# A change to a kernel

A Trainium2 kernel in raw Bass. Each change is traced through the code before it is run; then its result is given, and at the end why.

## The inputs

The reference program's inputs, by name, type and shape:

~~~text
x: float32 [6250, 96]
src: int32 [200000]
dst: int32 [200000]
edge_attr_32: float32 [200000, 32]
L0_gnn_W1: float32 [96, 96]
L0_gnn_b1: float32 [96]
L0_gnn_W2: float32 [96, 96]
L0_gnn_b2: float32 [96]
L0_gnn_ln_in_w: float32 [96]
L0_gnn_ln_in_b: float32 [96]
L0_gnn_ln_out_w: float32 [96]
L0_gnn_ln_out_b: float32 [96]
L1_gnn_W1: float32 [96, 96]
L1_gnn_b1: float32 [96]
L1_gnn_W2: float32 [96, 96]
L1_gnn_b2: float32 [96]
L1_gnn_gamma: float32 [96]
L1_gnn_beta: float32 [96]
L1_gnn_eps: float32 [1]
L2_gnn_W0: float32 [96, 96]
L2_gnn_b0: float32 [96]
L2_gnn_g0: float32 [96]
L2_gnn_be0: float32 [96]
L2_gnn_W1: float32 [96, 96]
L2_gnn_b1: float32 [96]
L2_gnn_g1: float32 [96]
L2_gnn_be1: float32 [96]
L3_gnn_W1_msg: float32 [96, 96]
L3_gnn_W1_edge: float32 [32, 96]
L3_gnn_W1_root: float32 [96, 96]
L3_gnn_b1: float32 [96]
L3_gnn_W2_msg: float32 [96, 96]
L3_gnn_W2_edge: float32 [32, 96]
L3_gnn_W2_root: float32 [96, 96]
L3_gnn_b2: float32 [96]
~~~

## The kernel

This version passes the check below. Parts that the changes do not touch are left out, as marked.

~~~python
from contextlib import ExitStack
import concourse.bass as bass
from concourse import mybir
P = 128
N = 6250
E = 200000
D = 96
DE = 32
NT = (N + P - 1) // P
GT = 4
NG = (NT + GT - 1) // GT
TT = NG * GT
TAIL = N - (NT - 1) * P
QUAD = 4 * P
CH = 16
HALF = CH * P
BODIES = (E + 2 * HALF - 1) // (2 * HALF)
HALVES = 2 * BODIES
EP = HALVES * HALF
SLOTS = 8
# ... lines 21 to 31 stand in the diff
        "L1_gnn_b1", "L1_gnn_b2", "L1_gnn_gamma", "L1_gnn_beta", "L2_gnn_b0", "L2_gnn_g0", "L2_gnn_be0",
        "L2_gnn_b1", "L2_gnn_g1", "L2_gnn_be1", "L3_gnn_b1", "L3_gnn_b2"]
# ... lines 34 to 36 left out
KINDS = [SUM, SUM, SUM, SUM, SUM, MAX, MAX]
def gnn_program(nc, a, out):
    with ExitStack() as ctx:
        def sb(name, shape, dt=F32):
            return ctx.enter_context(nc.sbuf_tensor(name, shape, dt))
        def ps(name, shape, dt=F32):
            return ctx.enter_context(nc.psum_tensor(name, shape, dt))
        def sem(name):
            return ctx.enter_context(nc.semaphore(name))
        table_d = nc.dram_tensor("table_scratch", (NT * P, D), F32, kind="Internal").ap()
# ... lines 47 to 52 stand in the diff
        V = sb("V", [P, TT, D])
        Z = sb("Z", [P, TT, D])
        rows = sb("rows", [P, len(ROWS), D])
        mats = sb("mats", [D, len(MATS), D])
        emats = sb("emats", [DE, 2, D])
        gin_eps = sb("gin_eps", [P, 1])
        iota_i = sb("iota_i", [P, P], I32)
        part_i = sb("part_i", [P, 1], I32)
        iota_f = sb("iota_f", [P, P])
        iota_b = sb("iota_b", [P, P], BF16)
        part_f = sb("part_f", [P, 1])
        ident = sb("ident", [P, P])
        upper = sb("upper", [P, P])
        ones = sb("ones", [P, P])
        real_row = sb("real_row", [P, 1])
        zero_b = sb("zero_b", [P, P], BF16)
        count = sb("count", [P, TT])
        upto = sb("upto", [P, TT])
        colsum = sb("colsum", [P, TT])
        has_edge = sb("has_edge", [P, TT])
        dinv = sb("dinv", [P, TT])
        last_row = sb("last_row", [P, TT], U32)
        last_a = sb("last_a", [P, TT], I32)
        last_b = sb("last_b", [P, TT], I32)
        mean = sb("mean", [P, TT])
        rstd = sb("rstd", [P, TT])
# ... lines 79 to 104 stand in the diff
        psM = ps("psM", [P, QUAD])
        psX = ps("psX", [P, QUAD])
# ... lines 107 to 110 left out
        s_iota = sem("iota_made")
# ... lines 112 to 118 left out
        s_cnt = sem("count_copied")
        s_pre = sem("prefix_done")
        s_v = sem("vector_chain")
        s_to_act = sem("vector_to_scalar")
# ... lines 123 to 141 stand in the diff
        s_yt = sem("linear_transpose_copied")
        s_lm = sem("linear_product_done")
        s_lo = sem("linear_product_copied")
        s_outr = sem("output_ready")
        s_out = sem("output_stored")
        def node(t):
            return t[:, 0:NT, :]
        def per_node(t):
            return t[:, 0:NT].unsqueeze(2).to_broadcast([P, NT, D])
        def per_feature(t):
            return t.unsqueeze(1).to_broadcast([P, NT, D])
# ... lines 153 to 156 left out
        LIN = [(U, "L0_gnn_W1", V), (U, "L0_gnn_W2", V), (U, "L1_gnn_W1", V), (U, "L1_gnn_W2", V),
               (H, "L2_gnn_W0", V), (H, "L2_gnn_W1", V), (H, "L3_gnn_W1_msg", V), (H, "L3_gnn_W1_root", V),
               (H, "L3_gnn_W2_msg", V), (H, "L3_gnn_W2_root", V)]
# ... lines 160 to 170 stand in the diff
                         ).then_inc(s_prev, 16)
            sp.dma_start(X[:, 0:NT - 1, :], a["x"][0:(NT - 1) * P, :].rearrange("(t p) d -> p t d", p=P)
                         ).then_inc(s_x, 16)
            sp.dma_start(X[0:TAIL, NT - 1, :], a["x"][(NT - 1) * P:N, :]).then_inc(s_x, 16)
            for i, name in enumerate(ROWS):
                sp.dma_start(rows[:, i, :], a[name].partition_broadcast(P)).then_inc(s_param, 16)
            for i, name in enumerate(MATS):
                sp.dma_start(mats[:, i, :], a[name]).then_inc(s_param, 16)
            for i, name in enumerate(EDGE_MATS):
                sp.dma_start(emats[:, i, :], a[name]).then_inc(s_param, 16)
            sp.dma_start(gin_eps[:, :], a["L1_gnn_eps"].partition_broadcast(P)).then_inc(s_param, 16)
# ... lines 182 to 207 stand in the diff
                         ).then_inc(s_out, 16)
            sp.dma_start(out[(NT - 1) * P:N, :], X[0:TAIL, NT - 1, :]).then_inc(s_out, 16)
            sp.wait_ge(s_out, 32)
        @block.gpsimd
# ... lines 212 to 239 stand in the diff
            pe.wait_ge(s_const, 1)
            hist = psX[:, 0:64]
            nc.tensor.matmul(hist, zero_b[:, :], zero_b[:, 0:64], start=True, stop=False)
            with pe.Fori(0, BODIES) as it:
                for h in range(2):
                    pe.wait_ge(s_hot, it * 2 + (h + 1))
                    for c in range(CH):
                        last = nc.tensor.matmul(hist, hot_lo[:, h, c, :], hot_hi[:, h, c, :], start=False, stop=False)
                    last.then_inc(s_hotu, 1)
            nc.tensor.matmul(hist, zero_b[:, :], zero_b[:, 0:64], start=False, stop=True).then_inc(s_hist, 1)
# ... lines 250 to 255 stand in the diff
                    pe.wait_ge(s_stage, g + (NG * j + 1))
                    pe.wait_ge(s_yt, g + (NG * j + 1))
                    for t in range(GT):
                        last = nc.tensor.transpose(psT[0:D, t * P:(t + 1) * P], stage[:, t, :], ident[:, :])
                    last.then_inc(s_lt, 1)
                    pe.wait_ge(s_yt, g + (NG * j + 2))
                    pe.wait_ge(s_lo, g + (NG * j + 1))
                    for t in range(GT):
                        last = nc.tensor.matmul(psM[:, t * D:(t + 1) * D], yT[:, t * P:(t + 1) * P], mat(w),
# ... lines 265 to 278 stand in the diff
                        if KINDS[k] == MAX:
                            last = nc.tensor.matmul(psF[b][0:D, c * P:(c + 1) * P], rows_in, ident[:, :],
# ... lines 281 to 295 stand in the diff
                        if s + 1 < SLOTS:
# ... lines 297 to 307 stand in the diff
                        nc.tensor.matmul(psX[:, i * D:(i + 1) * D], ones[:, :], bn_a[:, :], start=True, stop=True
# ... lines 309 to 318 stand in the diff
                act.wait_ge(s_to_act, handed[0])
                call().then_inc(s_from_act, 1)
            def square_and_root():
                from_vector(lambda: nc.scalar.activation(node(Z), node(Z), ACT.Square))
                from_vector(lambda: nc.scalar.activation(rstd[:, 0:NT], rstd[:, 0:NT], ACT.Sqrt))
            def linear(j):
                src, w, dst = LIN[j]
                act.wait_ge(s_lin, j + 1)
                with act.Fori(0, NG) as g:
                    act.wait_ge(s_lt, g + (NG * j + 1))
                    nc.scalar.copy(stage[:, :, :], src[:, bass.ds(g * GT, GT), :]).then_inc(s_stage, 1)
# ... lines 330 to 372 stand in the diff
            linear(6)
            conv(5)
            linear(7)
            linear(8)
            conv(6)
            linear(9)
        @block.vector
        def _(dve):
            chained, handed, to_pe = [0], [0], [0]
            V_ = nc.vector
            def link(ins):
                chained[0] += 1
                ins.then_inc(s_v, 1)
                dve.wait_ge(s_v, chained[0])
            def scalar_turn():
                handed[0] += 1
                dve.sem_inc(s_to_act, 1)
# ... lines 390 to 401 stand in the diff
            V_.tensor_scalar(ident[:, :], iota_f[:, :], part_f[:, 0:1], None, ALU.is_equal)
            V_.tensor_scalar(upper[:, :], iota_f[:, :], part_f[:, 0:1], None, ALU.is_ge)
            V_.tensor_scalar(real_row[:, :], part_f[:, :], float(TAIL), None, ALU.is_lt)
            V_.memset(hot_hi, 0.0).then_inc(s_const, 1)
# ... lines 406 to 411 stand in the diff
            link(V_.tensor_scalar(lo_i, dst_i, 7, None, ALU.logical_shift_right))
            link(V_.tensor_copy(hi_f, lo_i))
            with dve.Fori(0, BODIES) as it:
                for h in range(2):
                    dve.wait_ge(s_hotu, it * 2 + (h + 1))
                    for c in range(CH):
                        e = it * (2 * CH) + (h * CH + c)
                        V_.tensor_scalar(hot_lo[:, h, c, :], iota_b[:, :], lo_f[:, bass.ds(e, 1)], None, ALU.is_equal)
                        last = V_.tensor_scalar(hot_hi[:, h, c, 0:TT], iota_b[:, 0:TT], hi_f[:, bass.ds(e, 1)], None,
                                                ALU.is_equal)
                    last.then_inc(s_hot, 1)
            dve.wait_ge(s_hist, 1)
            V_.tensor_copy(count[:, :], psX[:, 0:TT]).then_inc(s_cnt, 1)
            dve.wait_ge(s_cnt, 1)
            V_.tensor_scalar(has_edge[:, :], count[:, :], 0.0, None, ALU.is_gt)
            link(V_.tensor_scalar(dinv[:, :], count[:, :], 1.0, None, ALU.add))
            scalar_turn()
# ... lines 429 to 437 stand in the diff
            link(V_.tensor_scalar(last_b[:, :], last_a[:, :], P - 1, 4, ALU.bitwise_and, ALU.logical_shift_left))
            V_.tensor_scalar(last_u, last_a[:, :], 7, CH - 1, ALU.logical_shift_right, ALU.bitwise_and)
            link(V_.tensor_scalar(last_a[:, :], last_a[:, :], 11, 11, ALU.logical_shift_right, ALU.logical_shift_left))
# ... lines 441 to 449 stand in the diff
                link(V_.tensor_reduce(mean[:, 0:NT], node(src), AX.X, ALU.add))
                link(V_.tensor_scalar(mean[:, 0:NT], mean[:, 0:NT], 1.0 / D, None, ALU.mult))
                link(V_.tensor_tensor(node(dst), node(src), per_node(mean), ALU.subtract))
                link(V_.tensor_copy(node(Z), node(dst)))
                scalar_turn()
                link(V_.tensor_reduce(rstd[:, 0:NT], node(Z), AX.X, ALU.add))
                link(V_.tensor_scalar(rstd[:, 0:NT], rstd[:, 0:NT], 1.0 / D, EPS, ALU.mult, ALU.add))
# ... lines 457 to 459 left out
                if w is not None:
                    link(V_.tensor_tensor(node(dst), node(dst), per_feature(row(w)), ALU.mult))
                    link(V_.tensor_tensor(node(dst), node(dst), per_feature(row(b)), ALU.add))
                if relu:
                    link(V_.tensor_scalar(node(dst), node(dst), 0.0, None, ALU.max))
            def linear(j):
                dve.sem_inc(s_lin, 1)
                with dve.Fori(0, NG) as g:
                    dve.wait_ge(s_lt, g + (NG * j + 2))
# ... lines 469 to 490 stand in the diff
                link(V_.tensor_tensor(node(dst), node(x), node(y), ALU.add))
            def add_row(t, name):
                link(V_.tensor_tensor(node(t), node(t), per_feature(row(name)), ALU.add))
# ... lines 494 to 500 stand in the diff
            layernorm(H, X, relu=True)
            layernorm(U, H, "L0_gnn_ln_in_w", "L0_gnn_ln_in_b")
            gcn(0, 0, "L0_gnn_b1")
            link(V_.tensor_scalar(node(U), node(U), 0.0, None, ALU.max))
            gcn(1, 1, "L0_gnn_b2")
# ... lines 506 to 512 stand in the diff
            link(V_.tensor_tensor(node(U), node(V), per_feature(row("L1_gnn_b1")), ALU.add))
            link(V_.tensor_scalar(node(U), node(U), 0.0, None, ALU.max))
            linear(3)
            add_row(V, "L1_gnn_b2")
            def clear_tail(t):
                link(V_.tensor_scalar(t[:, NT - 1, :], t[:, NT - 1, :], real_row[:, 0:1], None, ALU.mult))
            def feature_sums(t, i):
                link(V_.tensor_reduce(bn_a[:, :], node(t).rearrange("p t d -> p d t"), AX.X, ALU.add))
                dve.sem_inc(s_to_pe, 1)
# ... lines 522 to 554 left out
            V_.tensor_tensor(node(X), node(X), node(H), ALU.add).then_inc(s_outr, 1)
def kernel(**inputs):
# ... lines 557 to 559 left out
    src = np.pad(np.asarray(inputs["src"]), (0, EP - E))
    dst = np.pad(np.asarray(inputs["dst"]), (0, EP - E), constant_values=N)
    ea = np.pad(np.asarray(inputs["edge_attr_32"]), ((0, EP - E), (0, 0)))
# ... lines 563 to 568 stand in the diff
    aps = {}
    for name, v in arrays.items():
        dt = U32 if name == "src_chunks" else mybir.dt.from_np(v.dtype)
        aps[name] = nc.dram_tensor(f"in_{name}", v.shape, dt, kind="ExternalInput").ap()
    out = nc.dram_tensor("out_x", (N, D), F32, kind="ExternalOutput").ap()
    gnn_program(nc, aps, out)
    r = run_bass_kernel_spmd(nc, [{f"in_{k}": v for k, v in arrays.items()}], core_ids=[0])
    return r.results[0]["out_x"]
~~~

## The check

Each version is built for the chip and then run in the instruction-level simulator with its race detector on. The run must end, and the outputs must be finite and agree with the reference within bounds. A version can fail by a data race, a semaphore race, a deadlock, NaN or inf, wrong values, a read of memory that it has not written, or a refusal by the build. The simulator fills memory that was never written with NaN and refuses most reads of bytes that still belong to an earlier tile.

## Change 1, to the kernel above

~~~diff
--- before.py
+++ after.py
@@ -21,11 +21,21 @@
 EPS = 1e-5
 NEG = -3.38e38
 SUM, MAX = 0, 1
+W = 16
+WPT = P // W
+READ = 5
+KEYW = 1024
+ABLK = NT * P
+SPLIT = (NT + 1) // 2
+RING = 4
+PARTS = 3
+assert NT * W <= KEYW and NT % RING == 1
 ALU = mybir.AluOpType
 ACT = mybir.ActivationFunctionType
 AX = mybir.AxisListType
 F32 = mybir.dt.float32
 BF16 = mybir.dt.bfloat16
+F16 = mybir.dt.float16
 I32 = mybir.dt.int32
 U32 = mybir.dt.uint32
 ROWS = ["L0_gnn_ln_in_w", "L0_gnn_ln_in_b", "L0_gnn_b1", "L0_gnn_b2", "L0_gnn_ln_out_w", "L0_gnn_ln_out_b",
@@ -47,6 +57,8 @@
         scan_d = nc.dram_tensor("scan_scratch", (EP, D), F32, kind="Internal").ap()
         flag_d = [nc.dram_tensor(f"flag_scratch_{n}", (HALVES, HALF), BF16, kind="Internal").ap()
                   for n in ("sum", "max")]
+        keys_d = nc.dram_tensor("edge_keys_scratch", (EP, 2), F32, kind="Internal").ap()
+        adj_d = nc.dram_tensor("adjacency_scratch", (NT * P, ABLK), BF16, kind="Internal").ap()
         X = sb("X", [P, TT, D])
         H = sb("H", [P, TT, D])
         U = sb("U", [P, TT, D])
@@ -79,26 +91,67 @@
         bn_a = sb("bn_a", [P, D])
         bn_b = sb("bn_b", [P, D])
         bn_c = sb("bn_c", [P, D])
-        idx = sb("idx", [P, 2, CH], U32)
-        keep = sb("keep", [D, 2, HALF], BF16)
-        ea = sb("ea", [DE, 2, HALF])
-        ring = sb("ring", [P, SLOTS * 4, D])
-        scan = sb("scan", [D, 2, QUAD])
-        stored = sb("stored", [P, 2, CH, D])
+        window_of = sb("window_of", [P, P])
+        part_w = sb("part_w", [P, 1])
+        same_window = sb("same_window", [P, P])
+        before_i = sb("before_i", [P, TT], I32)
+        first_edge = sb("first_edge", [1, WPT * TT], I32)
+        real_count = sb("real_count", [P, TT])
+        excess = sb("excess", [P, 4])
+        excess_row = sb("excess_row", [1, P])
+        regular_f = sb("regular_f", [1, 1])
+        regular_i = sb("regular_i", [1, 1], I32)
         stage = sb("stage", [P, GT, D])
         yT = sb("yT", [D, GT * P])
+        region = sb("region", [P, (RING * ABLK + NT * PARTS * D) // 2])
+        used = [0]
+        def carve(parts, shape, dt=F32):
+            size = 1
+            for n in shape:
+                size *= n
+            words = size // (2 if dt == BF16 else 1)
+            piece = region[0:parts, used[0]:used[0] + words]
+            used[0] += words
+            if dt != F32:
+                piece = piece.bitcast(dt)
+            names = "abcd"[:len(shape)]
+            return piece.rearrange(f"p ({' '.join(names)}) -> p {' '.join(names)}",
+                                   **{n: v for n, v in zip(names[1:], shape[1:])})
+        adj = carve(P, [RING, NT, P], BF16)
+        parts = carve(P, [NT, PARTS, D], BF16)
+        used[0] = 0
+        idx = carve(P, [2, CH], U32)
+        keep = carve(D, [2, HALF], BF16)
+        ea = carve(DE, [2, HALF])
+        ring = carve(P, [SLOTS * 4, D])
+        scan = carve(D, [2, QUAD])
+        stored = carve(P, [2, CH, D])
+        used[0] = 0
+        hot_lo = carve(P, [2, CH, P], BF16)
+        hot_hi = carve(P, [2, CH, 64], BF16)
+        same = carve(HALVES, [HALF], BF16)
+        newseg = carve(HALVES, [HALF], BF16)
+        src_i = carve(HALVES, [HALF], I32)
+        key_i = carve(HALVES, [HALF], I32)
+        key_t = carve(HALVES, [HALF], I32)
+        set_up_end = used[0]
+        place_h = carve(P, [NT * W], BF16).bitcast(F16)
+        window_key = carve(P, [NT * WPT])
+        place_i = carve(P, [NT * W], I32)
+        window_key_i = carve(P, [NT * WPT], I32)
+        used[0] = 0
+        built = carve(P, [2, NT, P], BF16)
+        hot_src = carve(P, [2, READ, P], BF16)
+        hot_key = carve(P, [2, READ, NT * W], BF16)
+        keys = carve(P, [WPT, READ, 2])
+        assert used[0] <= set_up_end
         dst_i = H[:, :, :].rearrange("p t d -> p (t d)").bitcast(I32)[:, 0:HALVES * CH]
         lo_i = H[:, :, :].rearrange("p t d -> p (t d)").bitcast(I32)[:, HALVES * CH:2 * HALVES * CH]
         lo_f = U[:, :, :].rearrange("p t d -> p (t d)")[:, 0:HALVES * CH]
         hi_f = U[:, :, :].rearrange("p t d -> p (t d)")[:, HALVES * CH:2 * HALVES * CH]
         cur_i = V[:, :, :].rearrange("p t d -> p (t d)").bitcast(I32)[0:HALVES, 0:HALF]
         prev_i = V[:, :, :].rearrange("p t d -> p (t d)").bitcast(I32)[0:HALVES, HALF:2 * HALF]
-        same = Z[:, :, :].rearrange("p t d -> p (t d)")[0:HALVES, 0:HALF].bitcast(BF16)[:, 0:HALF]
-        newseg = Z[:, :, :].rearrange("p t d -> p (t d)")[0:HALVES, HALF:2 * HALF].bitcast(BF16)[:, 0:HALF]
-        hot_lo = ring[:, :, :].rearrange("p c d -> p (c d)").bitcast(BF16)[:, 0:2 * CH * P].rearrange(
-            "p (h c m) -> p h c m", h=2, c=CH)
-        hot_hi = stored[:, :, :, :].rearrange("p h c d -> p h (c d)").bitcast(BF16)[:, :, 0:CH * 64].rearrange(
-            "p h (c m) -> p h c m", m=64)
+        edge_keys = Z[:, :, :].rearrange("p t d -> p (t d)")[0:HALVES, 0:2 * HALF].rearrange("p (e k) -> p e k", k=2)
         psF = [ps(f"psF{i}", [P, QUAD]) for i in range(2)]
         psB = [ps(f"psB{i}", [P, QUAD]) for i in range(2)]
         psT = ps("psT", [P, QUAD])
@@ -123,19 +176,39 @@
         s_from_act = sem("scalar_to_vector")
         s_to_pe = sem("vector_to_tensor")
         s_from_pe = sem("tensor_to_vector")
-        s_tbl = sem("table_ready")
-        s_tblw = sem("table_written")
-        s_idx = [sem(f"idx_landed_{h}") for h in range(2)]
-        s_keep = [sem(f"keep_landed_{h}") for h in range(2)]
-        s_ea = [sem(f"edge_attr_landed_{h}") for h in range(2)]
-        s_g = [sem(f"gathered_{s}") for s in range(SLOTS)]
-        s_turn = sem("gather_turns")
-        s_fwd = sem("feature_major_done")
-        s_scan = sem("scan_done")
-        s_back = sem("edge_major_done")
-        s_evac = sem("edge_major_copied")
-        s_st = [sem(f"scan_stored_{h}") for h in range(2)]
-        s_agg = sem("aggregates_landed")
+        s_src = sem("src_loaded")
+        s_keys = sem("edge_keys_made")
+        s_keysw = sem("edge_keys_written")
+        s_before = sem("edges_before_made")
+        s_first = sem("first_edges_moved")
+        s_mode = sem("mode_decided")
+        s_kl = [sem(f"keys_landed_{j}") for j in range(WPT)]
+        s_hotw = sem("window_one_hots_made")
+        s_win = sem("window_counts_done")
+        s_wev = sem("window_counts_copied")
+        s_ast = [sem(f"adjacency_stored_{h}") for h in range(2)]
+        s_at = [sem(f"adjacency_landed_{r}") for r in range(RING)]
+        s_parts = sem("parts_ready")
+        s_dag = sem("product_done")
+        s_dev = sem("product_summed")
+        s_turn = sem("turns")
+        class EdgeSems:
+            def __init__(self, kind):
+                self.tbl = sem(f"{kind}_table_ready")
+                self.tblw = sem(f"{kind}_table_written")
+                self.idx = [sem(f"{kind}_idx_landed_{h}") for h in range(2)]
+                self.keep = [sem(f"{kind}_keep_landed_{h}") for h in range(2)]
+                self.ea = [sem(f"{kind}_edge_attr_landed_{h}") for h in range(2)]
+                self.g = [sem(f"{kind}_gathered_{s}") for s in range(SLOTS)]
+                self.fwd = sem(f"{kind}_feature_major_done")
+                self.scan = sem(f"{kind}_scan_done")
+                self.back = sem(f"{kind}_edge_major_done")
+                self.evac = sem(f"{kind}_edge_major_copied")
+                self.st = [sem(f"{kind}_scan_stored_{h}") for h in range(2)]
+                self.agg = sem(f"{kind}_aggregates_landed")
+        edge_sems = [EdgeSems("sum"), EdgeSems("max")]
+        def conv_sems(k):
+            return edge_sems[KINDS[k]], k - (5 if KINDS[k] == MAX else 0)
         s_lin = sem("linear_input_ready")
         s_stage = sem("linear_staged")
         s_lt = sem("linear_transposed")
@@ -160,11 +233,19 @@
         STEPS = [("lin", 0), ("conv", 0), ("lin", 1), ("conv", 1), ("conv", 2), ("lin", 2), ("lin", 3),
                  ("lin", 4), ("conv", 3), ("lin", 5), ("conv", 4),
                  ("lin", 6), ("conv", 5), ("lin", 7), ("lin", 8), ("conv", 6), ("lin", 9)]
+        def adj_tile(d):
+            return adj_d.rearrange("(d p) m -> d p m", p=P)[bass.ds(d, 1), :, :].rearrange("a p m -> p (a m)")
+        def tile_pairs(eng, step):
+            with eng.Fori(0, NT // 2) as i:
+                for buf in range(2):
+                    step(i * 2 + buf, buf, i)
+            step(NT - 1, 0, NT // 2)
         block = ctx.enter_context(nc.Block())
         @block.sync
         def _(sp):
             sp.dma_start(dst_i, a["dst_chunks"].rearrange("h p c -> p h c")).then_inc(s_dst, 16)
             sp.dma_start(cur_i, a["dst_line"].rearrange("(h e) -> h e", e=HALF)).then_inc(s_prev, 16)
+            sp.dma_start(src_i, a["src_line"].rearrange("(h e) -> h e", e=HALF)).then_inc(s_src, 16)
             sp.wait_ge(s_v, 2)
             sp.dma_start(prev_i[0:1, 1:HALF], a["dst_line"][0:HALF - 1].unsqueeze(0)).then_inc(s_prev, 16)
             sp.dma_start(prev_i[1:HALVES, :], a["dst_line"][HALF - 1:EP - 1].rearrange("(h e) -> h e", e=HALF)
@@ -182,26 +263,70 @@
             sp.wait_ge(s_flag, 1)
             sp.dma_start(flag_d[SUM], same).then_inc(s_flagw, 16)
             sp.dma_start(flag_d[MAX], newseg).then_inc(s_flagw, 16)
+            sp.wait_ge(s_keys, 1)
+            sp.dma_start(keys_d.rearrange("(h e) k -> h (e k)", e=HALF), edge_keys.rearrange("p e k -> p (e k)")
+                         ).then_inc(s_keysw, 16)
+            sp.wait_ge(s_before, 1)
+            for j in range(WPT):
+                sp.dma_start(first_edge[0:1, j * TT:(j + 1) * TT], before_i[W * j:W * j + 1, :]).then_inc(s_first, 16)
             sp.wait_ge(s_flagw, 32)
+            sp.wait_ge(s_keysw, 16)
+            sp.wait_ge(s_first, 16 * WPT)
+            sp.wait_ge(s_mode, 1)
+            mode = sp.value_load(regular_i[0:1, 0:1], min_val=0, max_val=1)
+            def build_loads():
+                def load_windows(d, buf, turn):
+                    for j in range(WPT):
+                        sp.wait_ge(s_hotw, d * WPT + (j + 1))
+                        sp.sem_inc(s_turn, 1)
+                        first = sp.value_load(first_edge[0:1, bass.ds(d + j * TT, 1)], min_val=0,
+                                              max_val=EP - READ * P)
+                        sp.dma_start(keys[:, j, :, :].rearrange("p c k -> p (c k)"),
+                                     keys_d[bass.ds(first, READ * P), :].rearrange("(p c) k -> p (c k)", c=READ)
+                                     ).then_inc(s_kl[j], 16)
+                tile_pairs(sp, load_windows)
+                sp.wait_ge(s_ast[0], 16 * (NT // 2 + 2))
+                sp.wait_ge(s_ast[1], 16 * (NT // 2 + 1))
+            def product_loads(k):
+                sp.wait_ge(s_dag, NT * k + RING)
+                with sp.Fori(0, NT // RING) as i:
+                    for r in range(RING):
+                        d = sp.snap(i * RING + r)
+                        sp.wait_ge(s_dag, i * RING + (NT * k + r + 1))
+                        sp.sem_inc(s_turn, 1)
+                        sp.dma_start(adj[:, r, :, :].rearrange("p t c -> p (t c)"), adj_tile(d)
+                                     ).then_inc(s_at[r], 16)
+                sp.wait_ge(s_dag, NT * k + NT)
+                sp.dma_start(adj[:, 0, :, :].rearrange("p t c -> p (t c)"), adj_tile(NT - 1)
+                             ).then_inc(s_at[0], 16)
             def conv_loads(k):
                 kind = KINDS[k]
-                sp.wait_ge(s_tbl, k + 1)
+                s_, n = conv_sems(k)
+                base = 8 * BODIES * n
+                sp.wait_ge(s_.tbl, n + 1)
                 sp.dma_start(table_d.rearrange("(t p) d -> p t d", p=P), node(H if k == 2 else V)
-                             ).then_inc(s_tblw, 16)
+                             ).then_inc(s_.tblw, 16)
                 with sp.Fori(0, BODIES) as it:
                     for h in range(2):
                         half = sp.snap(it * 2 + h)
-                        sp.wait_ge(s_fwd, it * 8 + (8 * BODIES * k + 4 * h + 4))
-                        sp.wait_ge(s_scan, it * 8 + (8 * BODIES * k + 4 * h + 4))
+                        sp.wait_ge(s_.fwd, it * 8 + (base + 4 * h + 4))
+                        sp.wait_ge(s_.scan, it * 8 + (base + 4 * h + 4))
                         sp.sem_inc(s_turn, 1)
                         sp.dma_start(idx[:, h, :], a["src_chunks"][bass.ds(half, 1), :, :].rearrange("a p c -> p (a c)")
-                                     ).then_inc(s_idx[h], 16)
+                                     ).then_inc(s_.idx[h], 16)
                         sp.dma_start(keep[:, h, :], flag_d[kind][bass.ds(half, 1), :].rearrange("a e -> (a e)")
-                                     .partition_broadcast(D)).then_inc(s_keep[h], 16)
+                                     .partition_broadcast(D)).then_inc(s_.keep[h], 16)
                         if kind == MAX:
                             sp.dma_start(ea[:, h, :], a["edge_attr_halves"][bass.ds(half, 1), :, :].rearrange(
-                                "a f e -> f (a e)")).then_inc(s_ea[h], 16)
-            for k in range(len(KINDS)):
+                                "a f e -> f (a e)")).then_inc(s_.ea[h], 16)
+            with sp.If(mode == 1):
+                build_loads()
+                for k in range(5):
+                    product_loads(k)
+            with sp.Else():
+                for k in range(5):
+                    conv_loads(k)
+            for k in (5, 6):
                 conv_loads(k)
             sp.wait_ge(s_outr, 1)
             sp.dma_start(out[0:(NT - 1) * P, :].rearrange("(t p) d -> p t d", p=P), X[:, 0:NT - 1, :]
@@ -212,28 +337,41 @@
         def _(pool):
             nc.gpsimd.iota(iota_i[:, :], pattern=[[1, P]], base=0, channel_multiplier=0).then_inc(s_iota, 1)
             nc.gpsimd.iota(part_i[:, :], pattern=[[0, 1]], base=0, channel_multiplier=1).then_inc(s_iota, 1)
-            for k in range(len(KINDS)):
-                pool.wait_ge(s_tblw, 16 * (k + 1))
+            nc.gpsimd.iota(place_i, pattern=[[1, NT * W]], base=0, channel_multiplier=0).then_inc(s_iota, 1)
+            nc.gpsimd.iota(window_key_i, pattern=[[KEYW, NT * WPT]], base=0, channel_multiplier=0).then_inc(s_iota, 1)
+            pool.wait_ge(s_mode, 1)
+            mode = pool.value_load(regular_i[0:1, 0:1], min_val=0, max_val=1)
+            def gathers(k):
+                s_, n = conv_sems(k)
+                pool.wait_ge(s_.tblw, 16 * (n + 1))
                 with pool.Fori(0, BODIES) as it:
                     for h in range(2):
-                        pool.wait_ge(s_idx[h], it * 16 + (16 * BODIES * k + 16))
-                        pool.wait_ge(s_fwd, it * 8 + (8 * BODIES * k + 4 * h + 4))
+                        pool.wait_ge(s_.idx[h], it * 16 + (16 * BODIES * n + 16))
+                        pool.wait_ge(s_.fwd, it * 8 + (8 * BODIES * n + 4 * h + 4))
                         pool.sem_inc(s_turn, 1)
                         for c in range(CH):
                             nc.gpsimd.indirect_dma_start(
                                 ring[:, h * CH + c, :], None, table_d,
                                 bass.IndirectOffsetOnAxis(ap=idx[:, h, c:c + 1], axis=0)
-                            ).then_inc(s_g[4 * h + c // 4], 16)
-                pool.wait_ge(s_st[0], 16 * (BODIES * (k + 1) + 1))
-                pool.wait_ge(s_st[1], 16 * (BODIES * (k + 1) + 1))
+                            ).then_inc(s_.g[4 * h + c // 4], 16)
+                pool.wait_ge(s_.st[0], 16 * (BODIES * (n + 1) + 1))
+                pool.wait_ge(s_.st[1], 16 * (BODIES * (n + 1) + 1))
                 for t in range(NT):
                     nc.gpsimd.indirect_dma_start(
                         Z[:, t, :], None, scan_d, bass.IndirectOffsetOnAxis(ap=last_row[:, t:t + 1], axis=0)
-                    ).then_inc(s_agg, 16)
+                    ).then_inc(s_.agg, 16)
+            with pool.If(mode == 0):
+                for k in range(5):
+                    gathers(k)
+            for k in (5, 6):
+                gathers(k)
         @block.tensor
         def _(pe):
-            pe.sem_inc(s_fwd, 8)
-            pe.sem_inc(s_back, 2)
+            for s_ in edge_sems:
+                pe.sem_inc(s_.fwd, 8)
+                pe.sem_inc(s_.back, 2)
+            pe.sem_inc(s_win, 2)
+            pe.sem_inc(s_dag, RING)
             pe.sem_inc(s_hotu, 2)
             pe.sem_inc(s_lt, 1)
             pe.sem_inc(s_lm, 1)
@@ -250,6 +388,43 @@
             pe.wait_ge(s_cnt, 1)
             nc.tensor.matmul(psT[:, 0:TT], upper[:, :], count[:, :], start=True, stop=True)
             nc.tensor.matmul(psM[:, 0:TT], ones[:, :], count[:, :], start=True, stop=True).then_inc(s_pre, 1)
+            pe.wait_ge(s_cnt, 2)
+            nc.tensor.matmul(psX[:, 64:64 + TT], same_window[:, :], real_count[:, :], start=True, stop=True
+                             ).then_inc(s_pre, 1)
+            pe.wait_ge(s_cnt, 3)
+            nc.tensor.transpose(psX[0:1, 256:256 + P], excess[:, 2:3], ident[:, :]).then_inc(s_pre, 1)
+            pe.wait_ge(s_mode, 1)
+            mode = pe.value_load(regular_i[0:1, 0:1], min_val=0, max_val=1)
+            def build():
+                pe.wait_ge(s_keysw, 16)
+                def count_windows(d, buf, turn):
+                    for j in range(WPT):
+                        b = j % 2
+                        pe.wait_ge(s_hotw, d * WPT + (j + WPT + 1))
+                        pe.wait_ge(s_wev, d * WPT + (j + 1))
+                        for c in range(READ):
+                            nc.tensor.matmul(psF[b][:, 0:SPLIT * W], hot_src[:, b, c, :], hot_key[:, b, c, 0:SPLIT * W],
+                                             start=(c == 0), stop=(c == READ - 1))
+                            last = nc.tensor.matmul(psB[b][:, 0:(NT - SPLIT) * W], hot_src[:, b, c, :],
+                                                    hot_key[:, b, c, SPLIT * W:NT * W],
+                                                    start=(c == 0), stop=(c == READ - 1))
+                        last.then_inc(s_win, 1)
+                tile_pairs(pe, count_windows)
+            def product(k):
+                pe.wait_ge(s_parts, k + 1)
+                def tile(i, r, landed):
+                    pe.wait_ge(s_at[r], landed)
+                    pe.wait_ge(s_dev, i * RING + (NT * k + r + 1))
+                    for t in range(NT):
+                        last = nc.tensor.matmul(psF[r % 2][:, 0:PARTS * D], adj[:, r, t, :],
+                                                parts[:, t, :, :].rearrange("p s d -> p (s d)"),
+                                                start=(t == 0), stop=(t == NT - 1))
+                    last.then_inc(s_dag, 1)
+                full = NT // RING
+                with pe.Fori(0, full) as i:
+                    for r in range(RING):
+                        tile(i, r, i * 16 + 16 * ((full + (r == 0)) * k + 1))
+                tile(full, 0, 16 * (full + 1) * (k + 1))
             def linear(j):
                 src, w, dst = LIN[j]
                 with pe.Fori(0, NG) as g:
@@ -265,14 +440,15 @@
                                                 start=True, stop=True)
                     last.then_inc(s_lm, 1)
             def conv(k):
-                base = 8 * BODIES * k
+                s_, n = conv_sems(k)
+                base = 8 * BODIES * n
                 def feature_major(it, s):
                     h, q, b = s // 4, s % 4, s % 2
-                    pe.wait_ge(s_scan, it * 8 + (base + s + 7))
-                    pe.wait_ge(s_g[s], it * 64 + (64 * BODIES * k + 64))
+                    pe.wait_ge(s_.scan, it * 8 + (base + s + 7))
+                    pe.wait_ge(s_.g[s], it * 64 + (64 * BODIES * n + 64))
                     if KINDS[k] == MAX:
-                        pe.wait_ge(s_ea[h], it * 16 + (16 * BODIES * (k - 5) + 16))
-                        nc.tensor.matmul(psF[b][0:D, :], emats[:, k - 5, :], ea[:, h, q * QUAD:(q + 1) * QUAD],
+                        pe.wait_ge(s_.ea[h], it * 16 + (16 * BODIES * n + 16))
+                        nc.tensor.matmul(psF[b][0:D, :], emats[:, n, :], ea[:, h, q * QUAD:(q + 1) * QUAD],
                                          start=True, stop=False)
                     for c in range(4):
                         rows_in = ring[:, 4 * s + c, :]
@@ -281,15 +457,15 @@
                                                     start=False, stop=(c == 3))
                         else:
                             last = nc.tensor.transpose(psF[b][0:D, c * P:(c + 1) * P], rows_in, ident[:, :])
-                    last.then_inc(s_fwd, 1)
+                    last.then_inc(s_.fwd, 1)
                 def edge_major(it, s):
                     b = s % 2
-                    pe.wait_ge(s_scan, it * 8 + (base + s + 9))
-                    pe.wait_ge(s_evac, it * 8 + (base + s + 1))
+                    pe.wait_ge(s_.scan, it * 8 + (base + s + 9))
+                    pe.wait_ge(s_.evac, it * 8 + (base + s + 1))
                     for c in range(4):
                         last = nc.tensor.transpose(psB[b][:, c * D:(c + 1) * D], scan[:, b, c * P:(c + 1) * P],
                                                    ident[0:D, 0:D])
-                    last.then_inc(s_back, 1)
+                    last.then_inc(s_.back, 1)
                 with pe.Fori(0, BODIES) as it:
                     feature_major(it, 0)
                     for s in range(SLOTS):
@@ -297,11 +473,18 @@
                             feature_major(it, s + 1)
                         edge_major(it, s)
             pe.wait_ge(s_param, 16 * (len(ROWS) + len(MATS) + len(EDGE_MATS) + 1))
+            with pe.If(mode == 1):
+                build()
             for what, n in STEPS:
                 if what == "lin":
                     linear(n)
+                elif KINDS[n] == MAX:
+                    conv(n)
                 else:
-                    conv(n)
+                    with pe.If(mode == 1):
+                        product(n)
+                    with pe.Else():
+                        conv(n)
                 if (what, n) == ("lin", 3):
                     for i in range(2):
                         pe.wait_ge(s_to_pe, i + 1)
@@ -309,10 +492,14 @@
                                          ).then_inc(s_from_pe, 1)
         @block.scalar
         def _(act):
-            act.sem_inc(s_evac, 2)
+            for s_ in edge_sems:
+                act.sem_inc(s_.evac, 2)
+                act.sem_inc(s_.st[0], 16)
+                act.sem_inc(s_.st[1], 16)
             act.sem_inc(s_lo, 1)
-            act.sem_inc(s_st[0], 16)
-            act.sem_inc(s_st[1], 16)
+            act.sem_inc(s_wev, 2)
+            act.sem_inc(s_ast[0], 16)
+            act.sem_inc(s_ast[1], 16)
             handed = [0]
             def from_vector(call):
                 handed[0] += 1
@@ -330,43 +517,66 @@
                     act.wait_ge(s_lm, g + (NG * j + 2))
                     nc.scalar.copy(dst[:, bass.ds(g * GT, GT), :],
                                    psM[:, 0:GT * D].rearrange("p (t d) -> p t d", d=D)).then_inc(s_lo, 1)
+            def build():
+                def collect(d, buf, turn):
+                    act.wait_ge(s_ast[buf], turn * 16 + 16)
+                    for j in range(WPT):
+                        b, at = j % 2, j * W
+                        act.wait_ge(s_win, d * WPT + (j + 3))
+                        nc.scalar.copy(built[:, buf, 0:SPLIT, at:at + W],
+                                       psF[b][:, 0:SPLIT * W].rearrange("p (t w) -> p t w", w=W))
+                        nc.scalar.copy(built[:, buf, SPLIT:NT, at:at + W],
+                                       psB[b][:, 0:(NT - SPLIT) * W].rearrange("p (t w) -> p t w", w=W)
+                                       ).then_inc(s_wev, 1)
+                    act.wait_ge(s_wev, d * WPT + (WPT + 2))
+                    act.dma_start(adj_tile(d), built[:, buf, :, :].rearrange("p t c -> p (t c)")
+                                  ).then_inc(s_ast[buf], 16)
+                tile_pairs(act, collect)
             def conv(k):
-                base = 8 * BODIES * k
+                s_, n = conv_sems(k)
+                base = 8 * BODIES * n
                 with act.Fori(0, BODIES) as it:
                     for s in range(SLOTS):
                         h, q, b = s // 4, s % 4, s % 2
                         if q == 0:
-                            act.wait_ge(s_st[h], it * 16 + (16 * BODIES * k + 16))
-                        act.wait_ge(s_back, it * 8 + (base + s + 3))
+                            act.wait_ge(s_.st[h], it * 16 + (16 * BODIES * n + 16))
+                        act.wait_ge(s_.back, it * 8 + (base + s + 3))
                         nc.scalar.copy(stored[:, h, q * 4:(q + 1) * 4, :],
-                                       psB[b][:, 0:4 * D].rearrange("p (c d) -> p c d", d=D)).then_inc(s_evac, 1)
+                                       psB[b][:, 0:4 * D].rearrange("p (c d) -> p c d", d=D)).then_inc(s_.evac, 1)
                         if q == 3:
-                            act.wait_ge(s_evac, it * 8 + (base + s + 3))
+                            act.wait_ge(s_.evac, it * 8 + (base + s + 3))
                             act.dma_start(
                                 scan_d.rearrange("(i p c) d -> i p (c d)", p=P, c=CH)[bass.ds(it * 2 + h, 1), :, :]
                                 .rearrange("a p m -> p (a m)"),
-                                stored[:, h, :, :].rearrange("p c d -> p (c d)")).then_inc(s_st[h], 16)
+                                stored[:, h, :, :].rearrange("p c d -> p (c d)")).then_inc(s_.st[h], 16)
             from_vector(lambda: nc.scalar.activation(dinv[:, 0:NT], dinv[:, 0:NT], ACT.Sqrt))
+            act.wait_ge(s_mode, 1)
+            mode = act.value_load(regular_i[0:1, 0:1], min_val=0, max_val=1)
+            with act.If(mode == 1):
+                build()
+            def sums(k):
+                with act.If(mode == 0):
+                    conv(k)
             square_and_root()
             square_and_root()
             linear(0)
-            conv(0)
+            sums(0)
             linear(1)
-            conv(1)
+            sums(1)
             square_and_root()
             square_and_root()
-            conv(2)
+            sums(2)
             linear(2)
             linear(3)
             from_vector(lambda: nc.scalar.activation(node(Z), node(Z), ACT.Square))
             from_vector(lambda: nc.scalar.activation(bn_b[:, :], bn_b[:, :], ACT.Sqrt))
             square_and_root()
             linear(4)
-            conv(3)
+            sums(3)
             from_vector(lambda: nc.scalar.activation(node(U), node(U), ACT.Tanh))
             square_and_root()
             linear(5)
-            conv(4)
+            sums(4)
             from_vector(lambda: nc.scalar.activation(node(U), node(U), ACT.Tanh))
             square_and_root()
             square_and_root()
@@ -390,12 +600,16 @@
                 dve.wait_ge(s_from_act, handed[0])
             link(V_.memset(prev_i[0:1, 0:1], -1))
             link(V_.memset(X[:, :, :], 0.0))
-            dve.sem_inc(s_scan, 8)
+            for s_ in edge_sems:
+                dve.sem_inc(s_.scan, 8)
+            dve.sem_inc(s_hotw, WPT)
+            dve.sem_inc(s_dev, 2)
             dve.sem_inc(s_yt, 1)
-            V_.memset(scan[:, :, :], 0.0)
             V_.memset(zero_b[:, :], 0.0)
             V_.memset(ones[:, :], 1.0)
-            dve.wait_ge(s_iota, 2)
+            dve.wait_ge(s_iota, 4)
+            V_.tensor_copy(place_h, place_i)
+            V_.tensor_copy(window_key, window_key_i)
             V_.tensor_copy(iota_f[:, :], iota_i[:, :])
             V_.tensor_copy(iota_b[:, :], iota_i[:, :])
             link(V_.tensor_copy(part_f[:, :], part_i[:, :]))
@@ -406,6 +620,18 @@
             dve.wait_ge(s_prev, 48)
             link(V_.tensor_tensor(same, cur_i, prev_i, ALU.is_equal))
             V_.tensor_scalar(newseg, same, -NEG, NEG, ALU.mult, ALU.add).then_inc(s_flag, 1)
+            dve.wait_ge(s_src, 16)
+            window_bits, key_bits, place_bits = W.bit_length() - 1, KEYW.bit_length() - 1, 7
+            link(V_.tensor_scalar(key_i, cur_i, window_bits, key_bits, ALU.logical_shift_right,
+                                  ALU.logical_shift_left))
+            link(V_.tensor_scalar(key_t, cur_i, W - 1, None, ALU.bitwise_and))
+            link(V_.tensor_tensor(key_i, key_i, key_t, ALU.bitwise_or))
+            link(V_.tensor_scalar(key_t, src_i, place_bits, window_bits, ALU.logical_shift_right,
+                                  ALU.logical_shift_left))
+            link(V_.tensor_tensor(key_i, key_i, key_t, ALU.bitwise_or))
+            link(V_.tensor_copy(edge_keys[:, :, 0], key_i))
+            link(V_.tensor_scalar(key_t, src_i, P - 1, None, ALU.bitwise_and))
+            V_.tensor_copy(edge_keys[:, :, 1], key_t).then_inc(s_keys, 1)
             dve.wait_ge(s_dst, 16)
             link(V_.tensor_scalar(lo_i, dst_i, P - 1, None, ALU.bitwise_and))
             link(V_.tensor_copy(lo_f, lo_i))
@@ -429,9 +655,30 @@
             V_.reciprocal(dinv[:, 0:NT], dinv[:, 0:NT])
             dve.wait_ge(s_pre, 1)
             link(V_.tensor_copy(colsum[:, :], psM[:, 0:TT]))
+            link(V_.tensor_copy(real_count[:, :], count[:, :]))
+            link(V_.tensor_scalar(real_count[:, NT - 1:NT], real_count[:, NT - 1:NT], real_row[:, 0:1], None, ALU.mult))
+            link(V_.tensor_scalar(last_b[:, 0:1], part_i[:, :], window_bits, None, ALU.logical_shift_right))
+            link(V_.tensor_copy(part_w[:, :], last_b[:, 0:1]))
+            link(V_.tensor_scalar(iota_i[:, :], iota_i[:, :], window_bits, None, ALU.logical_shift_right))
+            link(V_.tensor_copy(window_of[:, :], iota_i[:, :]))
+            V_.tensor_scalar(same_window[:, :], window_of[:, :], part_w[:, 0:1], None, ALU.is_equal
+                             ).then_inc(s_cnt, 1)
+            dve.wait_ge(s_pre, 2)
+            link(V_.tensor_reduce(excess[:, 0:1], psX[:, 64:64 + TT], AX.X, ALU.max))
+            link(V_.tensor_reduce(excess[:, 1:2], real_count[:, :], AX.X, ALU.max))
+            link(V_.tensor_scalar(excess[:, 0:1], excess[:, 0:1], float(READ * P), None, ALU.subtract))
+            link(V_.tensor_scalar(excess[:, 1:2], excess[:, 1:2], 256.0, None, ALU.subtract))
+            V_.tensor_tensor(excess[:, 2:3], excess[:, 0:1], excess[:, 1:2], ALU.max).then_inc(s_cnt, 1)
+            dve.wait_ge(s_pre, 3)
+            link(V_.tensor_reduce(regular_f[:, :], psX[0:1, 256:256 + P], AX.X, ALU.max))
+            link(V_.tensor_scalar(regular_f[:, :], regular_f[:, :], 0.0, None, ALU.is_le))
+            link(V_.tensor_copy(regular_i[:, :], regular_f[:, :]))
             link(V_.tensor_tensor_scan(upto[:, :], ones[:, 0:TT], colsum[:, :], 0.0, ALU.mult, ALU.add))
             link(V_.tensor_tensor(upto[:, :], upto[:, :], colsum[:, :], ALU.subtract))
             link(V_.tensor_tensor(upto[:, :], upto[:, :], psT[:, 0:TT], ALU.add))
+            link(V_.tensor_tensor(colsum[:, :], upto[:, :], count[:, :], ALU.subtract))
+            link(V_.tensor_scalar(colsum[:, :], colsum[:, :], float(EP - READ * P), None, ALU.min))
+            V_.tensor_copy(before_i[:, :], colsum[:, :]).then_inc(s_before, 1)
             link(V_.tensor_scalar(upto[:, :], upto[:, :], 1.0, 0.0, ALU.subtract, ALU.max))
             link(V_.tensor_copy(last_a[:, :], upto[:, :]))
             last_u = last_row[:, :].bitcast(I32)
@@ -441,9 +688,28 @@
             link(V_.tensor_tensor(last_u, last_u, last_b[:, :], ALU.bitwise_or))
             link(V_.tensor_tensor(last_u, last_u, last_a[:, :], ALU.bitwise_or))
             dve.wait_ge(s_flagw, 32)
+            dve.wait_ge(s_keysw, 16)
             link(V_.memset(H[:, :, :], 0.0))
             link(V_.memset(U[:, :, :], 0.0))
             link(V_.memset(V[:, :, :], 0.0))
+            dve.sem_inc(s_mode, 1)
+            mode = dve.value_load(regular_i[0:1, 0:1], min_val=0, max_val=1)
+            def build():
+                def one_hots(d, buf, turn):
+                    for j in range(WPT):
+                        b = j % 2
+                        dve.wait_ge(s_kl[j], d * 16 + 16)
+                        dve.wait_ge(s_win, d * WPT + (j + 1))
+                        for c in range(READ):
+                            V_.tensor_scalar(hot_src[:, b, c, :], iota_b[:, :], keys[:, j, c, 1:2], None, ALU.is_equal)
+                            last = V_.tensor_scalar(hot_key[:, b, c, :], place_h, window_key[:, bass.ds(d * WPT + j, 1)],
+                                                    keys[:, j, c, 0:1], ALU.add, ALU.is_equal)
+                        last.then_inc(s_hotw, 1)
+                tile_pairs(dve, one_hots)
+                dve.wait_ge(s_ast[0], 16 * (NT // 2 + 2))
+                dve.wait_ge(s_ast[1], 16 * (NT // 2 + 1))
+            with dve.If(mode == 1):
+                build()
             dve.wait_ge(s_x, 32)
             dve.wait_ge(s_param, 16 * (len(ROWS) + len(MATS) + len(EDGE_MATS) + 1))
             def layernorm(dst, src, w=None, b=None, relu=False):
@@ -469,22 +735,52 @@
                     dve.wait_ge(s_lm, g + (NG * j + 1))
                     V_.tensor_copy(yT[:, :], psT[0:D, :]).then_inc(s_yt, 1)
                 dve.wait_ge(s_lo, NG * (j + 1) + 1)
+            def product(k):
+                table = node(H if k == 2 else V)
+                link(V_.tensor_copy(parts[:, :, 0, :], table))
+                link(V_.tensor_tensor(node(Z), table, parts[:, :, 0, :], ALU.subtract))
+                link(V_.tensor_copy(parts[:, :, 1, :], node(Z)))
+                link(V_.tensor_tensor(node(Z), node(Z), parts[:, :, 1, :], ALU.subtract))
+                V_.tensor_copy(parts[:, :, 2, :], node(Z)).then_inc(s_parts, 1)
+                def tile(i, r, d):
+                    dve.wait_ge(s_dag, i * RING + (NT * k + r + RING + 1))
+                    V_.tensor_reduce(Z[:, d, :].rearrange("p a d -> p (a d)"),
+                                     psF[r % 2][:, 0:PARTS * D].rearrange("p (s d) -> p d s", d=D), AX.X, ALU.add
+                                     ).then_inc(s_dev, 1)
+                with dve.Fori(0, NT // RING) as i:
+                    for r in range(RING):
+                        tile(i, r, bass.ds(i * RING + r, 1))
+                tile(NT // RING, 0, slice(NT - 1, NT))
+                dve.wait_ge(s_dev, NT * (k + 1) + 2)
             def conv(k):
-                base = 8 * BODIES * k
+                s_, n = conv_sems(k)
+                if n == 0:
+                    V_.memset(scan[:, :, :], 0.0)
+                base = 8 * BODIES * n
                 op0, op1 = (ALU.add, ALU.max) if KINDS[k] == MAX else (ALU.mult, ALU.add)
-                dve.sem_inc(s_tbl, 1)
+                dve.sem_inc(s_.tbl, 1)
                 with dve.Fori(0, BODIES) as it:
                     for s in range(SLOTS):
                         h, q, b = s // 4, s % 4, s % 2
                         if q == 0:
-                            dve.wait_ge(s_keep[h], it * 16 + (16 * BODIES * k + 16))
-                        dve.wait_ge(s_fwd, it * 8 + (base + s + 9))
-                        dve.wait_ge(s_back, it * 8 + (base + s + 1))
-                        dve.wait_ge(s_scan, it * 8 + (base + s + 8))
+                            dve.wait_ge(s_.keep[h], it * 16 + (16 * BODIES * n + 16))
+                        dve.wait_ge(s_.fwd, it * 8 + (base + s + 9))
+                        dve.wait_ge(s_.back, it * 8 + (base + s + 1))
+                        dve.wait_ge(s_.scan, it * 8 + (base + s + 8))
                         V_.tensor_tensor_scan(scan[:, b, :], keep[:, h, q * QUAD:(q + 1) * QUAD], psF[b][0:D, :],
-                                              scan[:, 1 - b, QUAD - 1:QUAD], op0, op1).then_inc(s_scan, 1)
-                dve.wait_ge(s_agg, 16 * NT * (k + 1))
+                                              scan[:, 1 - b, QUAD - 1:QUAD], op0, op1).then_inc(s_.scan, 1)
+                dve.wait_ge(s_.agg, 16 * NT * (n + 1))
                 link(V_.tensor_tensor(node(Z), node(Z), per_node(has_edge), ALU.mult))
+            def sums(k):
+                before = chained[0]
+                with dve.If(mode == 1):
+                    product(k)
+                after = chained[0]
+                chained[0] = before
+                with dve.Else():
+                    conv(k)
+                    dve.sem_inc(s_v, after - chained[0])
+                chained[0] = after
             def scale(t):
                 link(V_.tensor_tensor(node(t), node(t), per_node(dinv), ALU.mult))
             def add(dst, x, y):
@@ -494,7 +790,7 @@
             def gcn(j, k, bias):
                 linear(j)
                 scale(V)
-                conv(k)
+                sums(k)
                 add(U, Z, V)
                 scale(U)
                 add_row(U, bias)
@@ -506,7 +802,7 @@
             layernorm(H, U, "L0_gnn_ln_out_w", "L0_gnn_ln_out_b")
             add(X, X, H)
             layernorm(H, X, relu=True)
-            conv(2)
+            sums(2)
             link(V_.tensor_scalar(gin_eps[:, :], gin_eps[:, :], 1.0, None, ALU.add))
             link(V_.scalar_tensor_tensor(node(U), node(H), gin_eps[:, 0:1], node(Z), ALU.mult, ALU.add))
             linear(2)
@@ -563,6 +859,7 @@
     arrays = {name: np.ascontiguousarray(inputs[name]) for name in ["x", "L1_gnn_eps"] + ROWS + MATS + EDGE_MATS}
     arrays["src_chunks"] = np.ascontiguousarray(src.reshape(HALVES, CH, P).transpose(0, 2, 1))
     arrays["dst_chunks"] = np.ascontiguousarray(dst.reshape(HALVES, CH, P).transpose(0, 2, 1))
+    arrays["src_line"] = src
     arrays["dst_line"] = dst
     arrays["edge_attr_halves"] = np.ascontiguousarray(ea.reshape(HALVES, HALF, DE).transpose(0, 2, 1))
     nc = bacc.Bacc("TRN2", target_bir_lowering=False, num_devices=1)
~~~

### Trace

1. Hunks in order.
- Constants: W=16, WPT=8, READ=5, KEYW=1024, RING=4, PARTS=3. NT=49, TT=52, BODIES=49, HALVES=98, EP=200704, NT*W=784, SPLIT=25.
- DRAM: `keys_d`, `adj_d`.
- SBUF: small tiles, and `region` with four overlaid layouts (product, edge scan, set-up, build). `edge_keys` lies in Z.
- Semaphores: `EdgeSems` per kind, and new ones for build and product.
- Sync: source and key DMAs, `first_edge`, `build_loads`, `product_loads`, If/Else.
- Pool: two more iotas; gathers behind If.
- Tensor: window sums, excess transpose, `build`, `product`, `conv` on the new semaphores.
- Scalar: initial increments, `build`, `sums`.
- Vector: keys, mode decision, `one_hots`, `product`, `conv` with `V_.memset(scan...)` moved in, `sums`.
- Host: `src_line`.

2. Space. Five node tiles take 99840 B. `region` is (25088+14112)/2 = 19600 words = 78400 B. 18 rows take 6912, mats about 3840, the new small tiles 3644, stage and yT 3584, the rest about 7 KiB. The total is near 203300 B against about 208 KiB, so it fits. PSUM keeps seven single-bank tiles.

3. Overlays. Product: adj 0..12544, parts 12544..19600. Edge: idx 32, keep 2048, ea 4096, ring 3072, scan at 9248..10272, stored to 13344. Set-up: 11264 words, then place_h, window_key, place_i and window_key_i to 13224. Build: built 6272, hot_src to 6912, hot_key to 10832, keys to 10912, under the assert. Does build overwrite live set-up data? `same` and `newseg` are released by `dve.wait_ge(s_flagw, 32)` before `dve.sem_inc(s_mode, 1)`, and Z's keys by `s_keysw`. place_h and window_key lie past built and keys. Product loads wait for both `s_ast` totals, which follow the last one-hot through PE and ACT.

4. Key arithmetic. key = (dst>>4)<<10 | (src>>7)<<4 | dst&15. The test is place + 1024*window == key. The largest value is 391*1024+783 = 401167, below 2^24, and 783 is exact in fp16. `built[:, buf, t, at:at+W]` holds source low bits on partitions and destinations on columns, so `adj[:, r, t, :]` as stationary operand gives destination by feature. Counts up to 256 are exact in bf16 and guarded by excess. Three bf16 parts carry an fp32 value. The padding destination 6250 is column 106 of tile 48, a row that is not output.

5. First edges. before = upto - count at partition 16j, clipped to 200064. A clipped read of 640 edges still reaches EP, so the window stays covered, and the bound of `value_load` is met.

6. Build semaphores, g = 8d+j. Keys DMA: s_hotw >= g+1 with 8 preset, so one-hot g-8 has finished. One-hots: s_win >= g+1 with 2 preset, so PE finished g-2. PE: s_hotw >= g+9, s_wev >= g+1. ACT: s_win >= g+3; before the store s_wev >= 8d+10. At g=0 the values are 1, 1, 9, 1, 3, 10; at g=391 PE asks 400 = 8+392. s_ast[0] ends at 16*26 (1+25) and s_ast[1] at 16*25, as awaited. These close exactly.

7. Product semaphores. A load of tile g waits s_dag >= 49k+g+1 with 4 preset, so g-4 is done; the last waits 49k+49, tile 44 done. Slot 0 receives 13 loads per product and the others 12, matching `full + (r == 0)`. Can tile 0 of k+1 overwrite bank 0 before tile 48 of k is reduced, both being bank 0? s_dev alone would permit it, but `pe.wait_ge(s_parts, k + 1)` follows `dve.wait_ge(s_dev, NT * (k + 1) + 2)`, which closes it. Rewriting Z after the last parts copy is ordered through s_parts, PE and s_dag.

8. Mode decision. psX columns 64..115 are written after s_cnt reaches 2, so count is already copied. The transpose waits for s_cnt 3, after linked reads of psX. The fp32 chain into `regular_i` is linked throughout, and s_mode follows linked memsets. Every engine waits for s_mode before `value_load`.

9. `sums` chain count: product links 4 times, conv once, and `dve.sem_inc(s_v, after - chained[0])` adds 3. Both branches leave s_v equal, so no later link starves or passes early.

10. Legality. `tensor_scalar` with two fp32 [P,1] scalars over an fp16 stream shares one scalar dtype. PE outputs of 400, 384 and 288 fp32 fit one bank. Pool iotas touch SBUF only.

11. The moved memset. Before, `V_.memset(scan[:, :, :], 0.0)` stood ahead of many `link` calls, so completion of later vector instructions covered it. Now `conv` reads:
`if n == 0: V_.memset(scan[:, :, :], 0.0)`, then `dve.sem_inc(s_.tbl, 1)`, then waits, then `tensor_tensor_scan(scan[:, b, :], ..., scan[:, 1 - b, QUAD - 1:QUAD], ...)`.
At it=0, s=0 the scan reads scan[:, 1, 511:512], written by the memset, as a [P,1] initial. Which wait covers the memset? It carries no increment. `s_.scan >= 8` is met by the preset of 8. `s_.back >= 1` is met by the preset 2.

12. Do keep and fwd order it indirectly? Both follow from `s_.tbl`, through the sync DMAs, gathers and PE. But `s_.tbl` is raised by a bare `sem_inc` right after the memset. The Trainium skill's PSUM page says a sequencer-only increment can fire once earlier instructions are dispatched, not complete. So that chain starts before the memset is known finished. No other vector engine instruction stands between memset and scan. The VectorE page says the drain does not make a same-engine read-after-write safe, and names a [P,1] operand read stale.

13. Is it reached? conv(5) has n == 0 and runs in either mode; in mode 0 conv(0) meets it too. Later scans wait `s_.scan` for their predecessor, so only the first one per kind is open. Elsewhere the code places a `link` before each bare `dve.sem_inc` that publishes vector results. By time the scan runs microseconds later, so the value would likely be right; what is lacking is the ordering.

14. Region reuse at conv(5): sync loads idx only after `s_.tbl`, which follows the completed fourth product, and PE has consumed every adj slot. This closes.

15. Weighing. Build, product, space and arithmetic close with exact counts. The one open place is the unlinked memset of `scan` before the first scan reads its initial column, present on every path. The forecast is a data race reported on `scan`. The doubt is whether the detector credits the bare `sem_inc` with the memset's completion; if so, the version passes.

Verdict before the run: it fails with a data race (chance of passing: 50 in 100).

### Result

The version failed with a data race.

~~~text
RaceCondition: Single-core race (core 0)
READ(region) without proper synchronization with prior op WRITE(region) which is DVE instruction #7595, but this READ is only synchronized with DVE instructions through #7594.
Prior Instruction I-9386 : DVE Memset wait:S[linear_product_copied]>=92 out=[dt.float32@region_set+9248:[[19600, 96], [1, 1024]]] mode=Const constant=0 
Current Instruction I-9409 : DVE TensorScalarPtr wait:S[max_scan_done]>=R[DVE_tmp_9406] out=[dt.float32@region_set+9248:[[19600, 96], [1, 512]]] in=[dt.bfloat16@region_set+64:[[39200, 96], [1, 512]], dt.float32@region_set+10271:[[19600, 96], [1, 1]], dt.float32@psF0_set:[[512, 96], [1, 512]]] op0=AluOpType.add reverse0=False op1=AluOpType.max reverse1=False apply_transpose=False is_tensor_scalar_addr=False is_scalar_tensor_tensor=True is_tensor_tensor_scan=True negate_second_output=False  update:S[max_scan_done]++1
~~~

## Trying a fix

Steps 11 to 13 found this fault. Memset I-9386, vector instruction #7595, writes `region` from word 9248; scan I-9409 reads word 10271, which is 9248+512+511, column 511 of the second `scan` buffer. `S[max_scan_done]` covers only through #7594. `link` must cover the memset before `s_.tbl`.

~~~diff
--- before.py
+++ after.py
@@ -756,5 +756,5 @@
                 s_, n = conv_sems(k)
                 if n == 0:
-                    V_.memset(scan[:, :, :], 0.0)
+                    link(V_.memset(scan[:, :, :], 0.0))
                 base = 8 * BODIES * n
                 op0, op1 = (ALU.add, ALU.max) if KINDS[k] == MAX else (ALU.mult, ALU.add)
~~~

The memset now raises `s_v` on completion, and the vector engine waits for it before raising `s_.tbl` and before the first scan. The count stays level: in the `Else` of `sums(0)`, `conv` links twice and `after - chained[0]` becomes 2 against the product's 4; `conv(5)` links alike in both modes. No space is added. The run stopped at the first max scan, so a later fault or wrong values could still show, but those counts close. Chance of passing: 87 in 100.

The patched version passed the check.

The run confirms that completion of the memset was what the scan lacked; the patch cures the fault, though the patched version was not run on a chip. It gives up the overlap of the two memsets with the `s_.tbl` hand-off. The message names `max_scan_done`, not the sum kind, so the product branch likely ran, leaving `conv(0)` unproven. One reading is false: "`S[max_scan_done]` covers only through #7594". The message ties #7594 to no semaphore. Nor must `link` come before `s_.tbl`: any wait for the memset's completion placed before the first scan would order the two.

## Why change 1 failed

The message reports the missing order; the rule is on the Trainium skill's PSUM and VectorE pages: a sequencer increment with no wait or drain between it and the engine's earlier work is no completion signal for that work, and a read-after-write between two consecutive vector instructions is not safe without a wait or an explicit drain. Before the change, the wait in `link(V_.tensor_copy(part_f[:, :], part_i[:, :]))` on a later vector instruction covered the memset. Stale [P,1] operands were measured back to back; here DMAs and PE work intervene, so harm on a chip is unclear.

The trace in hindsight. Steps 11 and 12 decided it, and both hold. Step 13 named `conv(5)` as reached in either mode, which the message bears out. Step 8 is wrong in one detail that does not bear on the failure: the vector engine does not wait for `s_mode` before its `value_load`; it raises `s_mode` itself, after the linked write of `regular_i`. Step 14's "fourth product" is `product(4)`, the fifth. The result settles the doubt of step 15: the detector does not credit the bare `sem_inc` with the memset's completion. In the patched version the 3 that step 9 adds to `s_v` becomes 2 for `conv(0)`, and the two branches still end level.

To carry over. Between a vector engine write and a later read of it on that engine, look for a wait on the completion of the write or of a later vector instruction; moving a write nearer to its reader can lose that wait. Presets and a bare `sem_inc` supply none.
